# A change to a kernel

A Trainium2 kernel in raw Bass. Each change is traced through the code before it is run; then its result is given, and at the end why.

## The inputs

From the reference program:

~~~python
kernel_name = 'mk_vit_tower_d1_tok_img768_r4_48a25b'
~~~

The reference program's inputs, by name, type and shape:

~~~text
x: float32 [64, 3, 96, 96]
L0_tok_conv_w: float32 [192, 3, 16, 16]
L0_tok_conv_b: float32 [192]
L0_tok_pos_table: float32 [1024, 192]
L0_attn_Wq: float32 [192, 192]
L0_attn_Wk: float32 [192, 192]
L0_attn_bk: float32 [192]
L0_attn_Wv: float32 [192, 192]
L0_attn_bv: float32 [192]
L0_attn_gq: float32 [192]
L0_attn_gk: float32 [192]
L0_attn_Wo: float32 [192, 192]
L0_attn_bo: float32 [192]
L0_ffn_Ws: float32 [192, 9]
L0_ffn_bs: float32 [9]
L0_ffn_W1: float32 [9, 192, 768]
L0_ffn_b1: float32 [9, 768]
L0_ffn_W2: float32 [9, 768, 192]
L0_ffn_b2: float32 [9, 192]
~~~

## The kernel

This version passes the check below. Parts that the changes do not touch are left out, as marked.

~~~python
from contextlib import ExitStack
import concourse.bass as bass
from concourse import mybir
F32 = mybir.dt.float32
I32 = mybir.dt.int32
ALU = mybir.AluOpType
ACT = mybir.ActivationFunctionType
AX = mybir.AxisListType
P = 128
IMAGES, CHANNELS, SIDE = 64, 3, 96
PATCH = 16
GRID = SIDE // PATCH
SEQ = GRID * GRID
TOKENS = IMAGES * SEQ
TILES = TOKENS // P
D = 192
DB = D - P
# ... lines 18 to 21 left out
TRIPLE = 3
TRIPLES = HEADS // TRIPLE
TW = TRIPLE * HD
OROWS = P - HD
CLEARED = 10
DFF = 768
FC = DFF // P
FH = DFF // 2
# ... lines 30 to 36 stand in the diff
FOUR = 4
FOURS = IMAGES // FOUR
FT = FOUR * SEQ
K3 = TRIPLE * SEQ
MB = 2 * FOUR
NP = 2 * MB
NS = NP * SEQ
NK = 2 * FOUR * K3
# ... lines 45 to 56 left out
RING = 4
TE = TILES * EXPERTS
# ... lines 59 to 75 left out
def placed(table, s, place):
    found = [t for t, at in table.items() if at == (s, place)]
    return found[0] if found else None
def placed_before(table, s, place=0):
    return len([t for t, at in table.items() if at < (s, place)])
TURNED = {}
for _s in range(STEPS):
    for _kind, _t in (("x", at_step(_s, XT_AT, TILES)), ("qk", at_step(_s, QKT_AT, TILES)),
                      ("y", placed(XN2_PLACE, _s, 0)), ("y", placed(XN2_PLACE, _s, 1))):
# ... lines 85 to 91 stand in the diff
        def sb(name, cols, dt=F32):
            return ctx.enter_context(nc.sbuf_tensor(name, [P, cols], dt))
        def sem(name):
            return ctx.enter_context(nc.semaphore(name))
        def psum(name, banks=1):
            return ctx.enter_context(nc.psum_tensor(name, [P, banks * 512], F32))
        conv_bank, turn_bank, qk_bank, vo_bank = (psum(n) for n in ("conv_bank", "turn_bank", "qk_bank", "vo_bank"))
        score_banks = psum("score_banks", 2)
# ... lines 100 to 110 stand in the diff
        CST = sb("CST", NCONST)
        WO = sb("WO", 2 * D)
        WR = sb("WR", 2 * EXPERTS)
        BS = sb("BS", EXPERTS)
        NEGHALF = sb("NEGHALF", 2)
        LOG = sb("LOG", TE)
        KEEP1 = sb("KEEP1", TILES)
# ... lines 118 to 136 stand in the diff
            assert marks[0] <= ARENA_COLS, marks
            return ARENA[:, a:a + n]
        PT = [cut(KC * P) for _ in range(2)]
        CW = cut(KC * D)
        WQKV = [cut(3 * D) for _ in range(2)]
        XN = [cut(D) for _ in range(2)]
        QKN = [cut(4 * P) for _ in range(2)]
        VST = [cut(D) for _ in range(2)]
        XT = [cut(2 * P) for _ in range(2)]
        V2 = [cut(FOUR * D) for _ in range(2)]
        VS = [cut(FOUR * TRIPLES * DB) for _ in range(2)]
# ... lines 148 to 159 stand in the diff
        R2 = [sb(f"R2{i}", TRIPLE * NP) for i in range(2)]
        GAIN = sb("GAIN", 4)
        HM = sb("HM", TRIPLE)
        PM = sb("PM", TRIPLE)
        GM = sb("GM", 2 * TRIPLE)
        STH = sb("STH", 6)
        STH2 = sb("STH2", 6)
        STQK = sb("STQK", 12)
        MVH = [sb(f"MVH{i}", 2) for i in range(2)]
        MVH2 = [sb(f"MVH2{i}", 2) for i in range(2)]
        MVQK = [sb(f"MVQK{i}", 4) for i in range(2)]
# ... lines 171 to 198 left out
        common_w_in = sem("common_w_in")
# ... lines 200 to 212 left out
        h_plus_xn = sem("h_plus_xn")
# ... lines 214 to 218 left out
        v_stored = [sem(f"v_stored{i}") for i in range(2)]
# ... lines 220 to 235 left out
        pv_done = sem("pv_done")
# ... lines 237 to 244 left out
        ffn_xt = sem("ffn_xt")
        f1_done = sem("f1_done")
        gelu_done = sem("gelu_done")
# ... lines 248 to 255 stand in the diff
        log_copied = sem("log_copied")
        rt = sem("rt")
# ... lines 258 to 263 stand in the diff
        zeroed = sem("zeroed")
        packed_zeroed = sem("packed_zeroed")
        scattered = sem("scattered")
        xr_in = [sem(f"xr_in{i}") for i in range(RING)]
# ... lines 268 to 270 left out
        y_added = [sem(f"y_added{i}") for i in range(RING)]
# ... lines 272 to 277 left out
        def _(sp):
# ... lines 279 to 287 left out
            for rows, n in ((slice(0, P), P), (slice(P, D + 1), DB + 1)):
                w = WQKV[rows.start // P][0:n]
                sp.dma_start(w[:, 0:D], w_qkv[rows, 0:D]).then_inc(qkv_w_in, 16)
                sp.dma_start(w[:, D:D + P], w_qkv[rows, D + DB:2 * D]).then_inc(qkv_w_in, 16)
                sp.dma_start(w[:, D + P:2 * D], w_qkv[rows, D:D + DB]).then_inc(qkv_w_in, 16)
                sp.dma_start(w[:, 2 * D:3 * D], w_qkv[rows, 2 * D:3 * D]).then_inc(qkv_w_in, 16)
# ... lines 294 to 297 left out
            def store_v(t):
                sp.wait_ge(v_copied, t + 1)
                sp.dma_start(v_dram[t * P:(t + 1) * P], VST[t % 2]).then_inc(v_stored[t % 2], 16)
            def load_v2(q):
                n = tiles_for(q)
                sp.wait_ge(v_stored[0], 16 * ((n + 1) // 2))
                sp.wait_ge(v_stored[1], 16 * (n // 2))
                if q >= 2:
                    sp.wait_ge(vs_ready, q - 1)
# ... lines 307 to 317 stand in the diff
            def load_gains():
                sp.wait_ge(cleared, CLEARED)
                for j, g in enumerate((gq, gk)):
                    for t in range(TRIPLES):
                        b, c = t % 2, t // 2
                        sp.dma_start(GAIN[b * DB:b * DB + TW, 2 * j + c:2 * j + c + 1], g[t * TW:(t + 1) * TW]).then_inc(gains_in, 16)
            def load_mixer():
                for t in range(TRIPLES):
                    b, c = t % 2, t // 2
                    sp.dma_start(WO[b * DB:b * DB + TW, c * D:(c + 1) * D], w_o[t * TW:(t + 1) * TW]).then_inc(mixer_w_in, 16)
                sp.dma_start(WO[OROWS:OROWS + 1, D:2 * D], w_o[D:D + 1]).then_inc(mixer_w_in, 16)
                sp.dma_start(WR[:, 0:EXPERTS], w_router[0:P]).then_inc(mixer_w_in, 16)
                sp.dma_start(WR[0:DB, EXPERTS:2 * EXPERTS], w_router[P:D]).then_inc(mixer_w_in, 16)
                sp.dma_start(BS[:], w_router[D:D + 1].to_broadcast([P, EXPERTS])).then_inc(mixer_w_in, 16)
                sp.dma_start(IDS[:], ids).then_inc(mixer_w_in, 16)
                sp.dma_start(B1[0:EXPERTS * FC, :], w1_rest[DB:DB + 1, :].rearrange("o (n p) -> (o n) p", p=P)).then_inc(b1_in, 16)
            for s in range(STEPS):
# ... lines 335 to 341 left out
                kv, k2, ke = at_step(s, PROJECT_AT + 2, TILES), at_step(s, SPREAD_AT + 2, FOURS), at_step(s, 9, EXPERTS)
                if kv is not None:
                    store_v(kv)
# ... lines 345 to 351 stand in the diff
                if ke == EXPERTS - 1:
                    sp.dma_start(B2[:], b2).then_inc(expert_w_in, 16)
            def store_base(t):
                sp.wait_ge(base_ready, t + 1)
                sp.dma_start(out[t * P:t * P + P], BASE[t % 4]).then_inc(out_stored[t % 4], 16)
            def load_group(n):
# ... lines 358 to 391 stand in the diff
            def conv(t):
                if t == 0:
                    pe.wait_ge(conv_w_in, 16)
# ... lines 395 to 399 left out
                for c in range(KC):
                    last = pe.matmul(conv_bank[:, 0:D], PT[t % 2][:, c * P:c * P + P], CW[:, c * D:c * D + D],
                                     start=c == 0, stop=c == KC - 1)
                last.then_inc(conv_done, 1)
            def transpose_tile(src, dst):
                pe.transpose(dst[:, 0:P], src[:, 0:P], ident)
                return pe.transpose(dst[0:DB, P:2 * P], src[:, P:D], ident)
            def turn_bank_free(kind, t):
                if TURNED[kind, t] > 1:
                    pe.wait_ge(taken, TURNED[kind, t] - 1)
# ... lines 410 to 415 left out
            def transpose_qk(t):
                pe.wait_ge(qk_normed, t + 1)
                turn_bank_free("qk", t)
                for j in range(4):
                    last = pe.transpose(turn_bank[:, j * P:j * P + P], QKN[t % 2][:, j * P:j * P + P], ident)
# ... lines 421 to 442 left out
            def scores(q):
# ... lines 444 to 448 left out
                for c in range(2):
                    for n in range(FOUR):
                        to = (n * 2 + c) * SEQ
                        m = c * FOUR + n
                        for b in range(2):
                            rows = slice(b * DB, b * DB + TW)
                            image = c * TOKENS + q * FT + n * SEQ
                            last = pe.matmul(half(score_banks, b)[0:K3, to:to + SEQ], KR[q % 2][rows, m * K3:(m + 1) * K3],
                                             QK[rows, image:image + SEQ], start=True, stop=True)
                last.then_inc(scores_done, 1)
            def weigh_v(q):
# ... lines 460 to 464 left out
                for c in range(2):
                    for n in range(FOUR):
                        for b in range(2):
                            at = (n * TRIPLES + 2 * c + b) * DB
                            m = b * MB + n * 2 + c
                            col = O_COL + c * FT + n * SEQ
                            last = pe.matmul(vo_bank[b * DB:b * DB + DB, col:col + SEQ], VS[q % 2][0:K3, at:at + DB],
# ... lines 472 to 483 left out
            def route(t):
# ... lines 485 to 493 left out
                to = logits_of(t)
                pe.matmul(to, x[:, 0:P], WR[:, 0:EXPERTS], start=True, stop=False)
                pe.matmul(to, x[0:DB, P:2 * P], WR[0:DB, EXPERTS:2 * EXPERTS], start=False, stop=True).then_inc(router_done, 1)
            def up_wide(n, x, w, banks, guard):
                for c in range(FC):
                    g, at = c // (FC // 2), c % (FC // 2) * P
                    if guard is not None and at == 0:
                        pe.wait_ge(gelu_done, 2 * guard + 1 + g)
                    pe.matmul(half(banks, g)[:, at:at + P], w[:, c * P:c * P + P], x[:, 0:P],
                              start=at == 0, stop=False, skip_group_check=True)
            def up_rest(x, w, banks):
                for c in range(FC // 2):
                    at = c * P
                    for g in range(2):
                        rows = slice(g * DB, g * DB + DB)
                        last = pe.matmul(half(banks, g)[:, at:at + P], w[rows, DFF + at:DFF + at + P], x[rows, P:2 * P],
                                         start=False, stop=True, skip_group_check=True)
                        if c == FC // 2 - 1:
                            last.then_inc(f1_done, 1)
            def down(n, h, expert, to):
                for c in range(FC):
                    if c % (FC // 2) == 0:
                        pe.wait_ge(gelu_done, 2 * n + 1 + c // (FC // 2))
                    last = pe.matmul(to[:, 0:D], h[:, c * P:c * P + P], W2[:, bass.ds((expert * FC + c) * D, D)],
                                     start=c == 0, stop=c == FC - 1)
                last.then_inc(y_done, 1)
            def common_up(t):
                if t == 0:
                    pe.wait_ge(common_w_in, 16 * 4)
                    pe.wait_ge(qk_normed, UP_AT - PROJECT_AT)
                    pe.wait_ge(b1_ready, 1)
                elif t + DOWN_AT <= LATE_AT:
                    pe.wait_ge(y_used, t)
                pe.wait_ge(taken, TURNED["y", t])
                up_wide(t, xn2_turned(t), W1, up_banks, t - 1 if t >= 1 else None)
                up_rest(xn2_turned(t), W1, up_banks)
            def common_down(t):
                if t + DOWN_AT >= LATE_AT:
                    pe.wait_ge(s_shifted, FOURS)
                    pe.wait_ge(log_copied, placed_before(ROUTE_PLACE, t + DOWN_AT, 2))
                    if t + DOWN_AT - 2 >= LATE_AT:
                        pe.wait_ge(y_used, t - 1)
                down(t, HT[t % 2], 0, common_bank(t))
            def count_ranks():
                pe.wait_ge(chosen, 1)
                pe.wait_ge(h2_added, TILES)
                pe.wait_ge(qk_normed, TILES)
                onehot = RT[:, 0:TE]
                pe.matmul(conv_bank[:, 0:TE], const("before"), onehot, start=True, stop=True)
# ... lines 543 to 548 stand in the diff
                    pe.wait_ge(ffn_xt, n - 1)
                elif n == 1:
                    pe.wait_ge(groups_ready, 1)
                transpose_tile(XF[n % RING], vo_bank if n % 2 else turn_bank).then_inc(ffn_t_done, 1)
# ... lines 553 to 560 left out
            for s in range(LATE_AT):
                kc, kx, kp, kq = (at_step(s, a, TILES) for a in (0, XT_AT, PROJECT_AT, QKT_AT))
                ks, kv = at_step(s, SCORE_AT, FOURS), at_step(s, WEIGH_AT, FOURS)
# ... lines 564 to 579 left out
                if s == B1_AT:
                    pe.wait_ge(b1_in, 16)
                    pe.transpose(half(up_banks, 0)[:, 0:EXPERTS * FC], B1[0:EXPERTS * FC, :],
                                 ident[0:EXPERTS * FC, 0:EXPERTS * FC]).then_inc(b1_turned, 1)
# ... lines 584 to 591 left out
            for s in range(LATE_AT, STEPS):
# ... lines 593 to 599 left out
                if s == STEPS - 1:
                    for n in range(2):
                        transpose_group(n)
# ... lines 603 to 629 stand in the diff
                act.wait_ge(turned, TURNED["x", t])
                if t >= 2:
                    act.wait_ge(v_done, t - 1)
                act.activation(XT[t % 2][:, 0:P], turn_bank[:, 0:P], ACT.Copy)
                act.activation(XT[t % 2][0:DB, P:2 * P], turn_bank[0:DB, P:2 * P], ACT.Copy).then_inc(taken, 1)
            def copy_twice(dst, src):
                act.activation(dst[:, 0:P], src[:, 0:P], ACT.Copy)
                act.activation(dst[0:DB, P:2 * P], src[0:DB, P:2 * P], ACT.Copy)
                return act.activation(dst[DB:P, P:2 * P], src[0:DB, P:2 * P], ACT.Copy)
# ... lines 639 to 641 left out
            def copy_v(t):
                act.wait_ge(v_done, t + 1)
                if t >= 2:
                    act.wait_ge(v_stored[t % 2], 16 * (t // 2))
                act.activation(VST[t % 2], vo_bank[:, 0:D], ACT.Copy).then_inc(v_copied, 1)
            def copy_qk(t):
                act.wait_ge(turned, TURNED["qk", t])
                qk = QK[:, :].rearrange("p (j n) -> p j n", j=4)
                act.activation(qk[:, :, t * P:(t + 1) * P], turn_bank[:, 0:4 * P].rearrange("p (j n) -> p j n", j=4),
                               ACT.Copy).then_inc(taken, 1)
            def copy_o(q):
                act.wait_ge(pv_done, q + 1)
                o = QK[0:OROWS, 0:2 * TOKENS].rearrange("p (c n) -> p c n", c=2)
                act.activation(o[:, :, q * FT:(q + 1) * FT],
                               vo_bank[0:OROWS, O_COL:O_COL + 2 * FT].rearrange("p (c n) -> p c n", c=2),
                               ACT.Copy).then_inc(o_copied, 1)
# ... lines 658 to 660 left out
            def gelu(n, h, b1, banks, guard):
                for g in range(2):
                    act.wait_ge(f1_done, 2 * n + 1 + g)
                    if guard is not None and g == 0:
                        act.wait_ge(y_done, guard + 1)
                    for c in range(FC // 2):
                        to = g * FH + c * P
                        bias = g * (FC // 2) + c
                        last = act.activation(h[:, to:to + P], half(banks, g)[:, c * P:c * P + P], ACT.Gelu,
                                              bias=b1[:, bias:bias + 1])
                    last.then_inc(gelu_done, 1)
            for s in range(STEPS):
# ... lines 673 to 687 left out
                if s == B1_AT:
                    act.wait_ge(b1_turned, 1)
                    act.activation(B1T[:, :], half(up_banks, 0)[:, 0:EXPERTS * FC], ACT.Copy).then_inc(b1_ready, 1)
                if ku is not None:
                    gelu(ku, HT[ku % 2], B1T, up_banks, ku - 2 if ku >= 2 else None)
# ... lines 693 to 697 left out
                    copy_xn2(ky1)
                if ks is not None:
                    exp_scores(ks)
# ... lines 701 to 714 stand in the diff
                return dve.tensor_scalar(dst, src, mv[:, 0:1], rstd, ALU.subtract, ALU.mult)
            for par in range(2):
                dve.memset(XT[par][DB:DB + 1, P:2 * P], 1.0).then_inc(set_up, 1)
# ... lines 718 to 725 left out
            def normalise_x(t):
                dve.wait_ge(h_rstd, t + 1)
                if t >= 2:
                    dve.wait_ge(turned, TURNED["x", t - 2])
                    dve.wait_ge(h_plus_xn, t - 1)
                norm(XN[t % 2], H[:, t * D:(t + 1) * D], MVH[t % 2], RSH[t % 2][:, 0:1]).then_inc(xn_ready, 1)
            def normalise_qk(t):
# ... lines 733 to 736 left out
                for j in range(2):
                    padded = QKN[t % 2][:, 2 * j * P:2 * (j + 1) * P].rearrange("p (t w) -> p t w", t=TRIPLES)[:, :, 0:TW]
                    last = norm(padded, bank[:, j * D:j * D + D].rearrange("p (t w) -> p t w", t=TRIPLES),
                                MVQK[t % 2][:, 2 * j:2 * j + 2], RSQK[t % 2][:, j:j + 1])
                last.then_inc(qk_normed, 1)
# ... lines 742 to 753 left out
            def stats_qk(t):
                dve.wait_ge(qk_done, t + 1)
                bank = qk_of(t)
                for j in range(2):
                    last = dve.bn_stats(STQK[:, 6 * j:6 * j + 6], bank[:, j * D:j * D + D])
# ... lines 759 to 761 left out
                for j in range(2):
                    last = dve.bn_aggr(MVQK[t % 2][:, 2 * j:2 * j + 2], STQK[:, 6 * j:6 * j + 6])
                last.then_inc(qk_aggr, 1)
            def shift_scores(q):
                dve.wait_ge(scores_done, q + 1)
                if q >= 2:
                    dve.wait_ge(pv_done, q - 1)
# ... lines 769 to 771 left out
                dve.reduce_max(top, scored, axis=AX.X).then_inc(max_ready, 1)
                dve.wait_ge(max_ready, q + 1)
                dve.tensor_tensor(PR[q % 2][0:K3, :].rearrange("p (b m q) -> p b m q", b=2, q=SEQ), scored,
                                  top.unsqueeze(3).to_broadcast([K3, 2, MB, SEQ]), ALU.subtract).then_inc(s_shifted, 1)
            def denominators(q):
                dve.wait_ge(exp_done, q + 1)
                dve.reduce_sum(SM[0:K3, :], PR[q % 2][0:K3, :].rearrange("p (m q) -> p m q", q=SEQ), axis=AX.X).then_inc(denom, 1)
# ... lines 779 to 785 left out
                shape = [K3, 2, MB, TRIPLE]
                dve.tensor_tensor(R2[q % 2][0:K3, :].rearrange("p (m b h) -> p b m h", b=2, h=TRIPLE),
                                  RC[0:K3, :].rearrange("p (b m) -> p b m", b=2).unsqueeze(3).to_broadcast(shape),
# ... lines 789 to 794 stand in the diff
                dve.tensor_copy(PM[0:K3, 0:2], const("parity", K3)).then_inc(masks, 1)
                dve.reduce_sum(PM[0:K3, 2:3], const("parity", K3), axis=AX.X).then_inc(masks, 1)
                dve.wait_ge(masks, 3)
                dve.tensor_scalar(PM[0:K3, 2:3], PM[0:K3, 2:3], -1.0, 1.0, ALU.mult, ALU.add).then_inc(masks, 1)
                for c in range(2):
                    last = dve.tensor_scalar(GM[:, c * TRIPLE:(c + 1) * TRIPLE], HM[:, :], GAIN[:, c:c + 1],
                                             GAIN[:, 2 + c:3 + c], ALU.mult, ALU.mult)
                last.then_inc(gains_ready, 1)
            def add_o(t):
                dve.wait_ge(h_plus_xn, t + 1)
                dve.wait_ge(w_done, t + 1)
                h = H[:, t * D:(t + 1) * D]
                dve.tensor_tensor(h, conv_bank[:, 0:D], h, ALU.add).then_inc(h2_added, 1)
# ... lines 808 to 816 left out
            def copy_logits(t):
# ... lines 818 to 820 left out
                dve.tensor_tensor(LOG[:, t * EXPERTS:(t + 1) * EXPERTS], logits_of(t), BS[:, :],
                                  ALU.add).then_inc(log_copied, 1)
# ... lines 823 to 831 left out
            def then(ins):
                steps[0] += 1
                ins.then_inc(rt, 1)
                dve.wait_ge(rt, steps[0])
            def te(n):
                return RT[:, n * TE:n * TE + TE]
            def by_tile(ap):
                return ap.rearrange("p (t e) -> p t e", e=EXPERTS)
            def by_expert(ap):
                return ap.rearrange("p (e t) -> p e t", t=TILES)
# ... lines 842 to 847 left out
            def per_e(n):
                return SMALLE[:, n * EXPERTS:n * EXPERTS + EXPERTS]
            onehot, scratch, shifted, exped = te(0), te(1), te(2), te(3)
            top, total, prob, inverse, is0, keep, pick = (small(n) for n in range(7))
            counts, running, before = te(4), te(5), te(6)
            def choose():
                dve.wait_ge(log_copied, TILES)
                then(dve.reduce_max(top, by_tile(LOG[:, :]), axis=AX.X))
                dve.tensor_tensor(by_tile(shifted), by_tile(LOG[:, :]), over_e(top), ALU.subtract).then_inc(log_shifted, 1)
# ... lines 857 to 859 left out
                dve.tensor_tensor(by_tile(onehot), over_t(const("first")), over_e(pick), ALU.is_equal).then_inc(chosen, 1)
            def shares():
                dve.wait_ge(log_exp, 1)
                then(dve.reduce_sum(total, by_tile(exped), axis=AX.X))
                dve.tensor_copy(is0, by_tile(onehot)[:, :, 0])
                then(dve.reciprocal(prob, total))
                then(dve.tensor_tensor(inverse, prob, is0, ALU.mult))
                then(dve.tensor_tensor(SHARE[:, :], prob, inverse, ALU.subtract))
                rows = XN2[:, :].rearrange("p (t w) -> p t w", w=ROW)
                dve.tensor_copy(rows[:, :, D], SHARE[:, :])
                dve.tensor_copy(rows[:, :, D + 1].bitcast(I32), IDS[:, :]).then_inc(rows_tagged, 1)
            def kept():
                then(dve.reciprocal(inverse, prob))
                then(dve.tensor_tensor(inverse, prob, inverse, ALU.mult))
                then(dve.tensor_scalar(keep, prob, -1.0, 1.0, ALU.mult, ALU.add))
                then(dve.tensor_tensor(inverse, inverse, keep, ALU.subtract))
# ... lines 876 to 898 stand in the diff
                cmp = GCMP[0:1, :].rearrange("p (g e) -> p g e", e=EXPERTS)
                then(dve.tensor_tensor(cmp, per_e(1)[0:1, :].unsqueeze(1).to_broadcast([1, GROUPS, EXPERTS]),
                                       const("groups", 1).unsqueeze(2).to_broadcast([1, GROUPS, EXPERTS]), ALU.is_le))
# ... lines 902 to 912 stand in the diff
                dve.scalar_tensor_tensor(out=BASE[t % 4].rearrange("p (g n) -> p g n", g=2),
                                         in0=COMMON[:, :, t * (D // 2):(t + 1) * (D // 2)], scalar=KEEP1[:, t:t + 1],
                                         in1=H[:, t * D:t * D + D].rearrange("p (g n) -> p g n", g=2),
                                         op0=ALU.mult, op1=ALU.add).then_inc(base_ready, 1)
# ... lines 917 to 925 left out
            for s in range(LATE_AT):
                kx, kq, kc, kp = (at_step(s, a, TILES) for a in (XT_AT, QKT_AT, 0, PROJECT_AT))
                ks, kv = at_step(s, SCORE_AT, FOURS), at_step(s, WEIGH_AT, FOURS)
# ... lines 929 to 953 left out
            for s in range(LATE_AT, STEPS):
                if s == RANKS_AT:
                    shares()
                    slots()
                mixer(s, 0)
                mixer(s, 1)
# ... lines 960 to 969 stand in the diff
                    more = min(bases[0] + 4, s - DOWN_AT + 1)
# ... lines 971 to 993 stand in the diff
            pool.memset(ZERO[:, 0:D + 1], 0.0).then_inc(zeroed, 1)
            pool.memset(ZERO[:, D + 1:ROW].bitcast(I32), TOKENS).then_inc(zeroed, 1)
            def add_bias(t0, t1):
                h = H[:, t0 * D:t1 * D].rearrange("p (t d) -> p t d", d=D)
                pool.tensor_tensor(h, h, CB[:, :].unsqueeze(1).to_broadcast([P, t1 - t0, D]), ALU.add).then_inc(h_set, 1)
            pool.wait_ge(pos_in[0], 32)
            add_bias(0, 2)
            def inverse_root(var, eps_in, to, counted, eps_done, half_power, done, t):
                pool.wait_ge(counted, t + 1)
                ride(pool)
                pool.tensor_scalar(eps_in, var, EPS, None, ALU.add).then_inc(eps_done, 1)
                pool.wait_ge(eps_done, t + 1)
                pool.tensor_tensor(to, eps_in, half_power, ALU.pow).then_inc(done, 1)
            def add_x(t):
                pool.wait_ge(xn_ready, t + 1)
                h = H[:, t * D:(t + 1) * D]
                pool.tensor_tensor(h, h, XN[t % 2], ALU.add).then_inc(h_plus_xn, 1)
            def spread(q):
# ... lines 1012 to 1016 left out
                for c in range(2):
                    keys = QK[:, (2 + c) * TOKENS + q * FT:(2 + c) * TOKENS + (q + 1) * FT].rearrange("p (n k) -> p n k", k=SEQ)
                    shape = [P, FOUR, TRIPLE, SEQ]
                    last = pool.tensor_tensor(KR[q % 2][:, c * NK // 2:(c + 1) * NK // 2].rearrange("p (n h k) -> p n h k", h=TRIPLE, k=SEQ),
# ... lines 1021 to 1023 left out
            def share(q):
# ... lines 1025 to 1030 left out
                pool.tensor_tensor(VS[q % 2][0:K3, :].rearrange("p (m w) -> p m w", w=DB)[:, :, 0:TW].rearrange("p m (h d) -> p m h d", d=HD),
                                   V2[q % 2][0:K3, :].rearrange("p (m h d) -> p m h d", h=TRIPLE, d=HD),
                                   R2[q % 2][0:K3, :].rearrange("p (m h) -> p m h", h=TRIPLE).unsqueeze(3).to_broadcast([K3, NP, TRIPLE, HD]),
                                   ALU.mult).then_inc(vs_ready, 1)
            for s in range(STEPS):
# ... lines 1036 to 1054 left out
                    for part in (1, 2):
                        if t == ROW_PARTS[part][0]:
                            pool.wait_ge(pos_in[part], 16)
                    add_bias(t, t + 2)
# ... lines 1059 to 1076 stand in the diff
                                        YR[n % RING], None, bounds_check=TOKENS - 1, oob_is_err=False,
                                        compute_op=ALU.add).then_inc(y_added[n % RING], 16)
def _consts(np):
    c = np.zeros((P, NCONST), np.float32)
# ... lines 1081 to 1087 left out
    put("thresholds", np.arange(TILES) * P)
    put("groups", np.arange(GROUPS))
# ... lines 1090 to 1095 left out
def _position_rows(np):
    edges = np.arange(1.0 / POS_TABLE_SIDE, 1.0, 1.0 / POS_TABLE_SIDE, dtype=np.float32)
    at = np.searchsorted(edges, np.arange(0.0, 1.0 - 1e-06, 1.0 / GRID, dtype=np.float32), side="right")
    return (at[:, None] * POS_TABLE_SIDE + at).reshape(-1)
def kernel(**inputs):
# ... lines 1101 to 1114 left out
    w1 = g["L0_ffn_W1"].transpose(1, 0, 2).reshape(D, EXPERTS * DFF)
# ... lines 1116 to 1139 left out
~~~

## The check

Each version is built for the chip and then run in the instruction-level simulator with its race detector on. The run must end, and the outputs must be finite and agree with the reference within bounds. A version can fail by a data race, a semaphore race, a deadlock, NaN or inf, wrong values, a read of memory that it has not written, or a refusal by the build. The simulator fills memory that was never written with NaN and refuses most reads of bytes that still belong to an earlier tile.

## Change 1, to the kernel above

~~~diff
--- before.py
+++ after.py
@@ -30,7 +30,11 @@
 WCOLS = DFF + FH
 EXPERTS = 9
 EPS = 1e-5
-GROUPS = (TOKENS + (EXPERTS - 1) * (P - 1)) // P
+HALF = P // 2
+HALVES = (TOKENS + (EXPERTS - 1) * (HALF - 1)) // HALF
+PAIRS = (HALVES + 1) // 2
+GROUPS = 2 * PAIRS
+EXPERT_HALVES = TOKENS // HALF
 ROW = D + 2
 ROW_PARTS = ((0, 2), (2, 8), (8, TILES))
 BASES_FIRST = 12
@@ -85,7 +89,7 @@
         if _t is not None:
             TURNED[_kind, _t] = len(TURNED) + 1
 def vit_kernel(nc, patches, conv_w, conv_b, pos, w_qkv, w_o, gq, gk, w_router, w1, w1_rest, w2, b2, consts, ids, out):
-    packed = nc.dram_tensor("packed_tokens", (GROUPS * P, ROW), F32, kind="Internal").ap()
+    packed = nc.dram_tensor("packed_tokens", (PAIRS * P, ROW), F32, kind="Internal").ap()
     v_dram = nc.dram_tensor("v_rows", (TOKENS, D), F32, kind="Internal").ap()
     v_by_image = v_dram.rearrange("(n k) d -> k n d", k=SEQ)
     with ExitStack() as ctx:
@@ -100,11 +104,10 @@
         up_banks = psum("up_banks", 2)
         def half(banks, g):
             return banks[:, g * 512:(g + 1) * 512]
-        W1 = sb("W1", WCOLS)
         B1T = sb("B1T", EXPERTS * FC)
-        B1R = [sb(f"B1R{i}", FC) for i in range(RING)]
         B1 = sb("B1", P)
-        W2 = sb("W2", EXPERTS * FC * D)
+        W2_COLS = FC * D
+        W2 = sb("W2", EXPERTS * W2_COLS)
         B2 = sb("B2", EXPERTS * D)
         H = sb("H", TILES * D)
         QK = sb("QK", 4 * TOKENS)
@@ -118,19 +121,20 @@
         SHARE = sb("SHARE", TILES)
         SLOT = sb("SLOT", TILES, I32)
         IDS = sb("IDS", TILES, I32)
-        SLOT_ROWS = sb("SLOT_ROWS", 2 * GROUPS)
+        SLOT_ROWS = sb("SLOT_ROWS", 2 * PAIRS)
+        THRESHOLDS = sb("THRESHOLDS", EXPERT_HALVES)
+        CMP = sb("CMP", EXPERTS * EXPERT_HALVES)
         GROUP_EXPERT = sb("GROUP_EXPERT", GROUPS, I32)
         XN2 = sb("XN2", TILES * ROW)
         XN2T = sb("XN2T", TILES * 2 * P)
-        HT = [sb(f"HT{i}", DFF) for i in range(2)]
         RT = sb("RT", 7 * TE)
         ZERO = sb("ZERO", ROW)
         def const(name, rows=P):
             a, b = CONSTS[name]
             return CST[0:rows, a:b]
-        ARENA_COLS = 12608
+        ARENA_COLS = 12608 + WCOLS
         ARENA = sb("ARENA", ARENA_COLS)
-        marks = [0]
+        marks = [WCOLS]
         def cut(n):
             a = marks[0]
             marks[0] += n
@@ -148,12 +152,23 @@
         KR = [cut(NK) for _ in range(2)]
         PR = [cut(NS) for _ in range(2)]
         marks[0] = 0
-        W1R = [cut(WCOLS) for _ in range(RING)]
-        XTF = [cut(2 * P) for _ in range(RING)]
-        XF = [cut(ROW) for _ in range(RING)]
-        YR = [cut(D) for _ in range(RING)]
-        BASE = [cut(D) for _ in range(4)]
+        W1ALL = cut(EXPERTS * WCOLS)
+        W1 = W1ALL[:, 0:WCOLS]
+        HB = [cut(DFF) for _ in range(2)]
+        HT = [sb(f"HT{i}", DFF) for i in range(2)]
         HTR = HT + [cut(DFF) for _ in range(2)]
+        WUP = [XN2T[:, i * WCOLS:(i + 1) * WCOLS] for i in range(4)]
+        WDOWN = [XN2[:, i * W2_COLS:(i + 1) * W2_COLS] for i in range(2)]
+        marks[0] = 0
+        def cut_k(n):
+            a = 2 * TOKENS + marks[0]
+            marks[0] += n
+            assert marks[0] <= 2 * TOKENS, marks
+            return QK[:, a:a + n]
+        XTF = [cut_k(2 * P) for _ in range(RING)]
+        XF = [cut_k(ROW) for _ in range(RING)]
+        YR = [cut_k(D) for _ in range(RING)]
+        BASE = [cut_k(D) for _ in range(4)]
         MX = sb("MX", NP)
         SM = sb("SM", NP)
         RC = sb("RC", NP)
@@ -248,8 +263,12 @@
         b1_in = sem("b1_in")
         b1_turned = sem("b1_turned")
         b1_ready = sem("b1_ready")
-        w1_in = [sem(f"w1_in{i}") for i in range(RING)]
-        b1_copied = sem("b1_copied")
+        up_w_in = sem("up_w_in")
+        up_w_copied = [sem(f"up_w_copied{i}") for i in range(2)]
+        down_w_in = [sem(f"down_w_in{i}") for i in range(2)]
+        half_up_done = sem("half_up_done")
+        half_biased = sem("half_biased")
+        pair_gelu_done = sem("pair_gelu_done")
         y_done = sem("y_done")
         y_used = sem("y_used")
         router_done = sem("router_done")
@@ -258,6 +277,7 @@
         log_shifted = sem("log_shifted")
         log_exp = sem("log_exp")
         chosen = sem("chosen")
+        thresholds_set = sem("thresholds_set")
         ranks_done = sem("ranks_done")
         slots_ready = sem("slots_ready")
         groups_ready = sem("groups_ready")
@@ -307,11 +327,12 @@
                 for copy in range(TRIPLE):
                     sp.dma_start(V2[q % 2][copy * SEQ:copy * SEQ + SEQ, :].rearrange("p (n d) -> p n d", n=FOUR),
                                  v_by_image[:, q * FOUR:(q + 1) * FOUR, :]).then_inc(v2_in[q % 2], 16)
-            def load_up(dst, e, landed):
-                sp.dma_start(dst[:, 0:DFF], w1[:, bass.ds(e * DFF, DFF)]).then_inc(landed, 16)
+            def load_up(e0, e1, landed):
+                dst = W1ALL[:, e0 * WCOLS:e1 * WCOLS].rearrange("p (e n) -> p e n", n=WCOLS)
+                sp.dma_start(dst[:, :, 0:DFF], w1[:, e0 * DFF:e1 * DFF].rearrange("p (e n) -> p e n", n=DFF)).then_inc(landed, 16)
+                rest = w1_rest[0:DB, e0 * DFF:e1 * DFF].rearrange("p (e n) -> p e n", n=DFF)
                 for g in range(2):
-                    sp.dma_start(dst[g * DB:g * DB + DB, DFF:WCOLS],
-                                 w1_rest[0:DB, bass.ds(e * DFF + g * FH, FH)]).then_inc(landed, 16)
+                    sp.dma_start(dst[g * DB:g * DB + DB, :, DFF:WCOLS], rest[:, :, g * FH:(g + 1) * FH]).then_inc(landed, 16)
             def load_down(e, landed):
                 cols = slice(e * FC * D, (e + 1) * FC * D)
                 sp.dma_start(W2[:, cols], w2[:, cols]).then_inc(landed, 16)
@@ -345,7 +366,7 @@
                 if k2 is not None:
                     load_v2(k2)
                 if ke == 0:
-                    load_up(W1, 0, common_w_in)
+                    load_up(0, 1, common_w_in)
                     load_down(0, common_w_in)
                 elif ke is not None:
                     load_down(ke, expert_w_in)
@@ -358,34 +379,40 @@
                 if n >= RING:
                     sp.wait_ge(ffn_t_done, n - RING + 1)
                 sp.dma_start(XF[n % RING], packed[n * P:(n + 1) * P]).then_inc(xr_in[n % RING], 16)
-            def load_group_up(n):
-                if n >= RING:
-                    sp.wait_ge(f1_done, 2 * (TILES + n - RING + 1))
-                expert = sp.value_load(GROUP_EXPERT[0:1, n:n + 1], min_val=0, max_val=EXPERTS - 1)
-                load_up(W1R[n % RING], expert, w1_in[n % RING])
-            sp.wait_ge(groups_ready, 1)
-            for n in range(2):
-                load_group_up(n)
+            def load_down_weights(n):
+                if 2 * n + 1 < HALVES:
+                    if n >= 2:
+                        sp.wait_ge(y_done, TILES + 2 * (n - 1))
+                    expert = sp.value_load(GROUP_EXPERT[0:1, 2 * n + 1:2 * n + 2], min_val=0, max_val=EXPERTS - 1)
+                    sp.dma_start(WDOWN[n % 2], w2[:, bass.ds(expert * W2_COLS, W2_COLS)]).then_inc(down_w_in[n % 2], 16)
+            sp.wait_ge(pv_done, FOURS)
+            sp.wait_ge(h_plus_xn, TILES)
+            for r in range(2):
+                sp.wait_ge(v_stored[r], 16 * (TILES // 2))
+            for e in range(1, EXPERTS):
+                load_up(e, e + 1, up_w_in)
             for t in range(BASES_FIRST):
                 store_base(t)
-            for n in range(2, RING):
-                load_group_up(n)
             sp.wait_ge(scattered, 16 * TILES)
             for n in range(2):
                 load_group(n)
             sp.dma_start(SLOT_ROWS[:, :].rearrange("p (g w) -> p g w", w=2),
                          packed.rearrange("(g p) w -> p g w", p=P)[:, :, D:ROW]).then_inc(slot_rows_in, 16)
+            sp.wait_ge(groups_ready, 1)
+            for n in range(2):
+                load_down_weights(n)
             for n in range(2, RING):
                 load_group(n)
             for t in range(BASES_FIRST, TILES):
                 store_base(t)
-            for n in range(RING, GROUPS):
-                load_group(n)
-                load_group_up(n)
+            for n in range(2, PAIRS):
+                if n >= RING:
+                    load_group(n)
+                load_down_weights(n)
             for ring4 in range(4):
                 sp.wait_ge(out_stored[ring4], 16 * len(range(ring4, TILES, 4)))
             for r in range(RING):
-                sp.wait_ge(y_added[r], 16 * len(range(r, GROUPS, RING)))
+                sp.wait_ge(y_added[r], 16 * len(range(r, PAIRS, RING)))
         @block.tensor
         def _(pe):
             ident = const("ident")
@@ -543,6 +570,8 @@
                 pe.matmul(qk_bank[:, 0:TE], const("ones"), onehot, start=True, stop=True).then_inc(ranks_done, 1)
             def group_banks(n):
                 return score_banks if n % 2 else up_banks
+            def halves_of(n):
+                return range(2 if 2 * n + 1 < HALVES else 1)
             def transpose_group(n):
                 pe.wait_ge(xr_in[n % RING], 16 * (n // RING + 1))
                 if n >= 2:
@@ -603,27 +632,57 @@
                 common_down(kd)
             pe.wait_ge(groups_ready, 1)
             pe.wait_ge(expert_w_in, 16 * EXPERTS)
-            def group_up(ns):
-                for n in ns:
-                    pe.wait_ge(w1_in[n % RING], 48 * (n // RING + 1))
-                    pe.wait_ge(ffn_xt, n + 1)
-                    if n == 1:
-                        pe.wait_ge(y_used, TILES)
-                    up_wide(TILES + n, XTF[n % RING], W1R[n % RING], group_banks(n), TILES + n - 2 if n != 1 else None)
-                for n in ns:
-                    up_rest(XTF[n % RING], W1R[n % RING], group_banks(n))
+            def group_up(n):
+                pe.wait_ge(ffn_xt, n + 1)
+                if n == 0:
+                    pe.wait_ge(gelu_done, 2 * TILES)
+                elif n == 1:
+                    pe.wait_ge(y_used, TILES)
+                else:
+                    pe.wait_ge(half_biased, 2 * (n - 1))
+                banks, x = group_banks(n), XTF[n % RING]
+                for h in halves_of(n):
+                    pe.wait_ge(up_w_copied[h], n + 1)
+                    for c in range(FC):
+                        g, at = c // (FC // 2), c % (FC // 2) * P
+                        for b in range(2):
+                            pe.matmul(half(banks, g)[b * HALF:(b + 1) * HALF, at + h * HALF:at + (h + 1) * HALF],
+                                      WUP[n % 2 * 2 + h][:, c * P + b * HALF:c * P + (b + 1) * HALF], x[:, h * HALF:(h + 1) * HALF],
+                                      start=h == 0 and at == 0, stop=False, skip_group_check=True)
+                for h in halves_of(n):
+                    for c in range(FC // 2):
+                        at = c * P
+                        for b in range(2):
+                            for g in range(2):
+                                rows = slice(g * DB, g * DB + DB)
+                                last = pe.matmul(half(banks, g)[b * HALF:(b + 1) * HALF, at + h * HALF:at + (h + 1) * HALF],
+                                                 WUP[n % 2 * 2 + h][rows, DFF + at + b * HALF:DFF + at + (b + 1) * HALF],
+                                                 x[rows, P + h * HALF:P + (h + 1) * HALF],
+                                                 start=False, stop=True, skip_group_check=True)
+                                if c == FC // 2 - 1 and b == 1:
+                                    last.then_inc(half_up_done, 1)
             def group_down(n):
-                expert = pe.value_load(GROUP_EXPERT[0:1, n:n + 1], min_val=0, max_val=EXPERTS - 1)
+                expert = pe.value_load(GROUP_EXPERT[0:1, 2 * n:2 * n + 1], min_val=0, max_val=EXPERTS - 1)
                 if n >= 2:
-                    pe.wait_ge(y_used, TILES + n - 1)
-                down(TILES + n, HTR[n % RING], expert, qk_bank if n % 2 else conv_bank)
-            for n in range(GROUPS):
-                if n + 2 < GROUPS:
+                    pe.wait_ge(y_used, TILES + 2 * (n - 1))
+                pe.wait_ge(pair_gelu_done, n + 1)
+                if 2 * n + 1 < HALVES:
+                    pe.wait_ge(down_w_in[n % 2], 16 * (n // 2 + 1))
+                to = qk_bank if n % 2 else conv_bank
+                for c in range(FC):
+                    for h in halves_of(n):
+                        w = WDOWN[n % 2][:, c * D:(c + 1) * D] if h else W2[:, bass.ds((expert * FC + c) * D, D)]
+                        last = pe.matmul(to[h * HALF:(h + 1) * HALF, 0:D], HTR[n % RING][:, c * P + h * HALF:c * P + (h + 1) * HALF],
+                                         w, start=c == 0, stop=c == FC - 1)
+                        if c == FC - 1:
+                            last.then_inc(y_done, 1)
+            for n in range(PAIRS):
+                if n + 2 < PAIRS:
                     transpose_group(n + 2)
-                group_up((n,))
+                group_up(n)
                 if n >= 1:
                     group_down(n - 1)
-            group_down(GROUPS - 1)
+            group_down(PAIRS - 1)
         @block.scalar
         def _(act):
             def copy_xt(t):
@@ -701,14 +760,28 @@
             def copy_group(n):
                 act.wait_ge(ffn_t_done, n + 1)
                 copy_twice(XTF[n % RING], vo_bank if n % 2 else turn_bank).then_inc(ffn_xt, 1)
+            def copy_up_weights(n):
+                if 2 * n + 1 < HALVES:
+                    expert = act.value_load(GROUP_EXPERT[0:1, 2 * n + 1:2 * n + 2], min_val=0, max_val=EXPERTS - 1)
+                    if n >= 2:
+                        act.wait_ge(half_up_done, 4 * (n - 1))
+                    act.activation(WUP[n % 2 * 2 + 1], W1ALL[:, bass.ds(expert * WCOLS, WCOLS)], ACT.Copy).then_inc(up_w_copied[1], 1)
+            act.wait_ge(groups_ready, 1)
+            act.wait_ge(up_w_in, 48 * (EXPERTS - 1))
             for n in range(2):
                 copy_group(n)
-            for n in range(GROUPS):
-                if n + 2 < GROUPS:
+                copy_up_weights(n)
+            for n in range(PAIRS):
+                if n + 2 < PAIRS:
                     copy_group(n + 2)
-                act.wait_ge(b1_copied, n + 1)
-                gelu(TILES + n, HTR[n % RING], B1R[n % RING], score_banks if n % 2 else up_banks,
-                     TILES + n - RING if n >= RING else (TILES - 1 if n < 2 else None))
+                act.wait_ge(half_biased, min(2 * n + 2, HALVES))
+                if n >= RING:
+                    act.wait_ge(y_done, TILES + 2 * (n - RING + 1))
+                elif n < 2:
+                    act.wait_ge(y_done, TILES)
+                act.activation(HTR[n % RING][:, 0:DFF], HB[n % 2][:, 0:DFF], ACT.Gelu).then_inc(pair_gelu_done, 1)
+                if n + 2 < PAIRS:
+                    copy_up_weights(n + 2)
         @block.vector
         def _(dve):
             def norm(dst, src, mv, rstd):
@@ -789,6 +862,8 @@
                                   PM[0:K3, :].unsqueeze(1).unsqueeze(1).to_broadcast(shape), ALU.mult).then_inc(denom, 1)
             def make_masks():
                 dve.wait_ge(consts_in, 16)
+                dve.tensor_scalar(THRESHOLDS[:, :], const("groups")[:, 0:EXPERT_HALVES], float(HALF), None,
+                                  ALU.mult).then_inc(thresholds_set, 1)
                 dve.wait_ge(gains_in, 128)
                 heads = const("heads_a")
                 dve.tensor_tensor(HM[:, :], heads[:, 0:TRIPLE], heads[:, DB // HD:DB // HD + TRIPLE], ALU.add).then_inc(masks, 1)
@@ -876,23 +951,26 @@
                 then(dve.tensor_tensor(inverse, inverse, is0, ALU.mult))
                 then(dve.tensor_tensor(KEEP1[:, :], keep, inverse, ALU.add))
             def slots():
+                dve.wait_ge(thresholds_set, 1)
                 dve.wait_ge(ranks_done, 1)
                 then(dve.tensor_copy(by_expert(counts), qk_bank[:, 0:TE].rearrange("p (t e) -> p e t", e=EXPERTS)))
                 then(dve.tensor_tensor_scan(running, const("keep"), counts, 0.0, ALU.mult, ALU.add))
                 then(dve.tensor_tensor(before, running, counts, ALU.subtract))
-                then(dve.tensor_tensor(by_expert(scratch), by_expert(running)[:, :, TILES - 1].unsqueeze(2).to_broadcast([P, EXPERTS, TILES]),
-                                       const("thresholds").unsqueeze(1).to_broadcast([P, EXPERTS, TILES]), ALU.is_gt))
-                then(dve.reduce_sum(per_e(0), by_expert(scratch), axis=AX.X))
+                over = CMP[:, :].rearrange("p (e j) -> p e j", j=EXPERT_HALVES)
+                shape = [P, EXPERTS, EXPERT_HALVES]
+                then(dve.tensor_tensor(over, by_expert(running)[:, :, TILES - 1].unsqueeze(2).to_broadcast(shape),
+                                       THRESHOLDS[:, :].unsqueeze(1).to_broadcast(shape), ALU.is_gt))
+                then(dve.reduce_sum(per_e(0), over, axis=AX.X))
                 then(dve.memset(per_e(0)[:, 0:1], 0.0))
                 then(dve.tensor_tensor_scan(per_e(1), const("ones")[:, 0:EXPERTS], per_e(0), 0.0, ALU.mult, ALU.add))
                 then(dve.tensor_tensor(per_e(2), per_e(1), per_e(0), ALU.subtract))
-                then(dve.tensor_scalar(per_e(3), per_e(2), float(P), None, ALU.mult))
+                then(dve.tensor_scalar(per_e(3), per_e(2), float(HALF), None, ALU.mult))
                 then(dve.tensor_tensor(by_expert(before), by_expert(before), per_e(3).unsqueeze(2).to_broadcast([P, EXPERTS, TILES]), ALU.add))
                 then(dve.tensor_tensor(by_tile(scratch), conv_bank[:, 0:TE].rearrange("p (t e) -> p t e", e=EXPERTS),
                                        before.rearrange("p (e t) -> p t e", t=TILES), ALU.add))
                 then(dve.tensor_tensor(scratch, scratch, onehot, ALU.mult))
                 then(dve.reduce_sum(top, by_tile(scratch), axis=AX.X))
-                then(dve.tensor_scalar(pick, by_tile(onehot)[:, :, 0], float(GROUPS * P), None, ALU.mult))
+                then(dve.tensor_scalar(pick, by_tile(onehot)[:, :, 0], float(PAIRS * P), None, ALU.mult))
                 then(dve.tensor_tensor(top, top, pick, ALU.add))
                 dve.tensor_copy(SLOT[:, :], top).then_inc(slots_ready, 1)
             def group_experts():
@@ -902,11 +980,6 @@
                 then(dve.reduce_sum(SMALL[0:1, 8 * TILES:8 * TILES + GROUPS], cmp, axis=AX.X))
                 dve.tensor_scalar(GROUP_EXPERT[0:1, :], SMALL[0:1, 8 * TILES:8 * TILES + GROUPS], float(EXPERTS - 1), None,
                                   ALU.min).then_inc(groups_ready, 1)
-            def copy_b1(n):
-                expert = dve.value_load(GROUP_EXPERT[0:1, n:n + 1], min_val=0, max_val=EXPERTS - 1)
-                if n >= RING:
-                    dve.wait_ge(gelu_done, 2 * (TILES + n - RING + 1))
-                dve.tensor_copy(B1R[n % RING][:, :], B1T[:, bass.ds(expert * FC, FC)]).then_inc(b1_copied, 1)
             def base(t):
                 if t >= 4:
                     dve.wait_ge(out_stored[t % 4], 16 * (t // 4))
@@ -960,10 +1033,6 @@
                 add_common(s - DOWN_AT)
                 if s == RANKS_AT:
                     group_experts()
-                    dve.wait_ge(groups_ready, 1)
-                    dve.wait_ge(b1_ready, 1)
-                    for n in range(2):
-                        copy_b1(n)
                     kept()
                 if s > RANKS_AT:
                     dve.wait_ge(y_used, s - DOWN_AT + 1)
@@ -971,23 +1040,54 @@
                     for t in range(bases[0], more):
                         base(t)
                     bases[0] = more
-            for n in range(2, RING):
-                copy_b1(n)
+            dve.wait_ge(b1_ready, 1)
+            def dve_expert(n, h):
+                return dve.value_load(GROUP_EXPERT[0:1, 2 * n + h:2 * n + h + 1], min_val=0, max_val=EXPERTS - 1)
+            def halves_of(n):
+                return range(2 if 2 * n + 1 < HALVES else 1)
+            def copy_up_weights(n):
+                expert = dve_expert(n, 0)
+                if n >= 2:
+                    dve.wait_ge(half_up_done, 4 * (n - 1))
+                dve.tensor_copy(WUP[n % 2 * 2], W1ALL[:, bass.ds(expert * WCOLS, WCOLS)]).then_inc(up_w_copied[0], 1)
+            def add_b1(n):
+                for h in halves_of(n):
+                    expert = dve_expert(n, h)
+                    dve.wait_ge(half_up_done, min(4 * n + 4, 2 * HALVES))
+                    if n >= 2 and h == 0:
+                        dve.wait_ge(pair_gelu_done, n - 1)
+                    banks = (score_banks if n % 2 else up_banks)[:, :].rearrange("p (g w) -> p g w", g=2)[:, :, 0:FH]
+                    shape = [P, 2, FC // 2, HALF]
+                    bias = B1T[:, bass.ds(expert * FC, FC)].rearrange("p (g c) -> p g c", g=2)
+                    dve.tensor_tensor(HB[n % 2].rearrange("p (g c k) -> p g c k", g=2, k=P)[:, :, :, h * HALF:(h + 1) * HALF],
+                                      banks.rearrange("p g (c k) -> p g c k", k=P)[:, :, :, h * HALF:(h + 1) * HALF],
+                                      bias.unsqueeze(3).to_broadcast(shape), ALU.add).then_inc(half_biased, 1)
             def add_group(n):
-                expert = dve.value_load(GROUP_EXPERT[0:1, n:n + 1], min_val=0, max_val=EXPERTS - 1)
-                dve.wait_ge(y_done, TILES + n + 1)
-                if n >= RING:
-                    dve.wait_ge(y_added[n % RING], 16 * (n // RING))
+                y = YR[n % RING]
+                for h in halves_of(n):
+                    rows = slice(h * HALF, (h + 1) * HALF)
+                    expert = dve_expert(n, h)
+                    dve.wait_ge(y_done, TILES + 2 * n + h + 1)
+                    if n >= RING and h == 0:
+                        dve.wait_ge(y_added[n % RING], 16 * (n // RING))
+                    dve.tensor_tensor(y[rows], (qk_bank if n % 2 else conv_bank)[rows, 0:D],
+                                      B2[rows, bass.ds(expert * D, D)], ALU.add).then_inc(y_used, 1)
                 if n == 0:
                     dve.wait_ge(slot_rows_in, 16)
-                y = YR[n % RING]
-                dve.tensor_tensor(y, (qk_bank if n % 2 else conv_bank)[:, 0:D], B2[:, bass.ds(expert * D, D)], ALU.add).then_inc(y_used, 1)
-                dve.wait_ge(y_used, TILES + n + 1)
+                dve.wait_ge(y_used, TILES + min(2 * n + 2, HALVES))
                 dve.tensor_scalar(y, y, SLOT_ROWS[:, 2 * n:2 * n + 1], None, ALU.mult).then_inc(y_scaled, 1)
-            for n in range(GROUPS):
-                add_group(n)
-                if n + RING < GROUPS:
-                    copy_b1(n + RING)
+            dve.wait_ge(groups_ready, 1)
+            dve.wait_ge(up_w_in, 48 * (EXPERTS - 1))
+            dve.wait_ge(f1_done, 2 * TILES)
+            for n in range(2):
+                copy_up_weights(n)
+            for n in range(PAIRS):
+                add_b1(n)
+                if n + 2 < PAIRS:
+                    copy_up_weights(n + 2)
+                if n >= 1:
+                    add_group(n - 1)
+            add_group(PAIRS - 1)
         @block.gpsimd
         def _(pool):
             pool.memset(NEGHALF[:, :], -0.5).then_inc(zeroed, 1)
@@ -1059,18 +1159,18 @@
                 if s == ZERO_AT:
                     pool.wait_ge(zeroed, 3)
                     pool.dma_start(packed.rearrange("(g p) d -> p g d", p=P),
-                                   ZERO[:, :].unsqueeze(1).to_broadcast([P, GROUPS, ROW])).then_inc(packed_zeroed, 16)
+                                   ZERO[:, :].unsqueeze(1).to_broadcast([P, PAIRS, ROW])).then_inc(packed_zeroed, 16)
             pool.wait_ge(packed_zeroed, 16)
             pool.wait_ge(slots_ready, 1)
             pool.wait_ge(rows_tagged, 1)
             for t in range(TILES):
                 pool.indirect_dma_start(packed, bass.IndirectOffsetOnAxis(ap=SLOT[:, t:t + 1], axis=0),
                                         xn2_row(t), None,
-                                        bounds_check=GROUPS * P - 1, oob_is_err=False).then_inc(scattered, 16)
+                                        bounds_check=PAIRS * P - 1, oob_is_err=False).then_inc(scattered, 16)
             pool.wait_ge(slot_rows_in, 16)
             for ring4 in range(4):
                 pool.wait_ge(out_stored[ring4], 16 * len(range(ring4, TILES, 4)))
-            for n in range(GROUPS):
+            for n in range(PAIRS):
                 pool.wait_ge(y_scaled, n + 1)
                 ride(pool)
                 pool.indirect_dma_start(out, bass.IndirectOffsetOnAxis(ap=SLOT_ROWS[:, 2 * n + 1:2 * n + 2].bitcast(I32), axis=0),
~~~

### Trace

1. The hunks, in order.
 - Constants: HALVES, PAIRS, GROUPS = 2·PAIRS, EXPERT_HALVES; `packed` gets PAIRS·P rows.
 - SBUF: W1 and HT move, B1R goes, THRESHOLDS and CMP come. ARENA grows by WCOLS and W1ALL, HB lie in it. WUP lies over XN2T, WDOWN over XN2, and XTF, XF, YR, BASE over the upper half of QK.
 - Semaphores: up_w_in, up_w_copied, down_w_in, half_up_done, half_biased, pair_gelu_done, thresholds_set.
 - SP: loads all experts' up weights, and per-pair down weights through `load_down_weights`.
 - PE: `group_up` and `group_down` by 64-token halves.
 - ACT and DVE: copy up weights; DVE adds the bias; ACT takes the Gelu from HB; `slots` uses 64-row units.
 - Pool: PAIRS in place of GROUPS.

2. Sizes. TOKENS = 64·36 = 2304, TILES = 18. HALVES = (2304 + 8·63)//64 = 2808//64 = 43, PAIRS = 22, GROUPS = 44, EXPERT_HALVES = 36. The eight routed experts need at most 43 halves, and `packed` has 2816 rows, so every slot fits. Expert 0 is shifted by 2816, past `bounds_check=PAIRS * P - 1`. THRESHOLDS runs 0 to 35·64, so `is_gt` counts ceil(count/64). That closes.

3. Does the aliasing fit? WCOLS = 768 + 384 = 1152, so four WUP take 4608 = 18·256 columns of XN2T exactly. WDOWN takes 2304 of XN2's 18·194 = 3492. W1ALL takes 10368, HB 1536 and the two HTR 1536, in total 13440 of 13760. `cut_k` gives 1024 + 776 + 768 + 768 = 3336 of 4608. All fit. The SBUF growth is near 2 KiB and the whole total cannot be formed, since several allocations are left out.

4. Are the old bytes dead when overwritten?
 - W1ALL loads follow `sp.wait_ge(pv_done, FOURS)`, `h_plus_xn` at TILES and both `v_stored` counts; these cover VS, V2, QKN, XT, XN and VST.
 - WDOWN loads follow `sp.wait_ge(scattered, 16 * TILES)`, the last reader of XN2.
 - WUP on DVE follows `dve.wait_ge(f1_done, 2 * TILES)`; ACT has passed the same f1_done counts in its common `gelu` calls, and groups_ready lies behind all routing.
 - Where COMMON lies is left out, so its overlap with the upper half of QK cannot be judged.

5. Is the half-wise accumulation legal? In `group_up`, `start=h == 0 and at == 0` fires once per bank g and per 64-partition block b. The Trainium skill's PSUM page says that such a matmul clears the bits of the bank over the quadrants it writes. So b = 0 clears quadrants 0 and 1 and b = 1 clears 2 and 3, and half 1's first writes overwrite. The rest matmuls use row tile g only into bank g, so two row tiles never meet in a bank. In `group_down` each h starts its own quadrants, and DVE reading rows 0 to 63 while PE ends rows 64 to 127 is on different quadrants. That closes.

6. Counts. half_up_done gains 4 per full pair and 2 for pair 21, which makes 86 = 2·HALVES, matching `min(4 * n + 4, 2 * HALVES)`. half_biased ends at 43. up_w_in ends at 8·48 = 384, the awaited value. y_done gains 18 from the common tiles, then one per half, so 20 after pair 0 and 22 after pair 1.

7. Do the PE loop and the SP loop feed each other? PE runs:
 `if n + 2 < PAIRS: transpose_group(n + 2)`, then `group_up(n)`, then `group_down(n - 1)`.
 SP, with RING = 4, has issued groups 0 to 3 and down weights 0 and 1 before its last loop, which is:
 `for n in range(2, PAIRS): if n >= RING: load_group(n)`, then `load_down_weights(n)`.
 First trips of PE: n = 0 transposes group 2 and runs up(0). n = 1 transposes group 3, runs up(1) and down(0); y_done becomes 20.
 SP at n = 2 loads no group, and waits in `sp.wait_ge(y_done, TILES + 2 * (n - 1))` for 18 + 2 = 20, which is met.

8. SP at n = 3 again loads no group, since 3 < RING, and 2·3 + 1 = 7 < 43, so it waits for y_done ≥ 18 + 4 = 22. That needs both halves of pair 1, meaning `group_down(1)`, which PE runs at the end of its trip n = 2.
 PE's trip n = 2 opens with `transpose_group(4)`, which waits `pe.wait_ge(xr_in[n % RING], 16 * (n // RING + 1))`, that is xr_in[0] ≥ 32. Group 0's load gave 16. The other 16 come only from `load_group(4)`, which SP issues at n = 4, after its n = 3 wait.
 So SP waits for PE's down(1), and PE waits for SP's load of group 4.

9. Can anything break that cycle? `load_group` is the printed source of xr_in and is called for groups 0 and 1, then `range(2, RING)`, then this loop. y_done is raised by `down` for the 18 common tiles and by `group_down`. The common tiles are exhausted at 18, because `down` is no longer called for groups. PE takes its instructions in program order, so down(1) cannot pass the wait in transpose_group(4). The other engines cannot help: ACT's `copy_group(4)` waits on ffn_t_done ≥ 5, and DVE's `add_group(1)` waits on y_done. In the removed SP loop, `load_group_up` waited on f1_done of group n - RING, which PE reached without needing the group being loaded; the new wait reaches only two pairs back.

10. Remaining places, briefly. HB reuse is held by pair_gelu_done at n - 1. HTR reuse is held by y_done at TILES + 2·(n - 3). Bank reuse in `group_up` is held by half_biased at 2·(n - 1). XTF[n % 4] is rewritten only after transpose n, which PE runs after up(n - 3). No earlier fault shows: the matmul partitions start at 0 or 64, and DVE's bias read has four dims with a single PSUM input.

11. Weighing: the cycle of steps 7 and 8 depends on no timing and is reached at the third pair on every schedule. The unseen position of COMMON is only a possible fault. The forecast is that the run stops with SP waiting for y_done = 22 and PE waiting for xr_in[0] = 32, a deadlock.

Verdict before the run: it deadlocks (chance of passing: 3 in 100).

### Result

The version deadlocked.

~~~text
DeadlockException: Deadlock detected!
simulate(): machine quiescent with 9 timeline(s) still parked — deadlock:
  Core 0: PE waits for SP, SP waits for PE.
  Core 0: PE is stuck at I-2677 (EventSemaphore, just before kernel.py:432): xr_in0 (Sem186) is 16 and must be >= 32. SP I-392 (DMACopy, kernel.py:381) would add 16, but comes 5 instructions after I-378, where SP is stuck; 4 more instructions would add to it.
  Core 0: SP is stuck at I-378 (TensorLoad, kernel.py:386): y_done (Sem171) is 20 and must be >= 22. PE I-2801 (Matmult, kernel.py:675) would add 1, but comes 72 instructions after I-2677, where PE is stuck; 40 more instructions would add to it.
  Core 0: PL is stuck at I-9736 (EventSemaphore, just before kernel.py:1176): y_scaled (Sem192) is 1 and must be >= 2. DVE I-7520 (TensorScalarPtr, kernel.py:1078) would add 1, but comes 23 instructions after I-7441, where DVE is stuck; 20 more instructions would add to it.
  Core 0: DVE is stuck at I-7441 (EventSemaphore, just before kernel.py:1062): half_up_done (Sem168) is 8 and must be >= 12. PE I-2718 (Matmult, kernel.py:658) would add 1, but comes 38 instructions after I-2677, where PE is stuck; 77 more instructions would add to it.
  Core 0: ACT is stuck at I-5818 (Activation, kernel.py:695): ffn_t_done (Sem156) is 4 and must be >= 5. PE I-2679 (Matmult, kernel
~~~

## Trying a fix

Step 8 found this cycle: SP I-378 holds y_done at 20 of 22 in `load_down_weights(3)`, while PE I-2677 holds xr_in0 at 16 of 32 for `load_group(4)`. SP must issue each load of group n + 2 before the down weights of pair n.

~~~diff
--- before.py
+++ after.py
@@ -407,6 +407,6 @@
                 store_base(t)
             for n in range(2, PAIRS):
-                if n >= RING:
-                    load_group(n)
+                if n + 2 < PAIRS:
+                    load_group(n + 2)
                 load_down_weights(n)
             for ring4 in range(4):
~~~

Groups 4 to 21 are still loaded once each. At n, `load_group(n + 2)` needs ffn_t_done at n - 1, and the weight wait needs pair n - 2, whose trip transposes at most group n + 1, already loaded. XF and WDOWN keep their guards, and no space is added. The main risk is a fault hidden in later pairs, above all the last one, with its single half; its counts of 43 and 86 close. Chance of passing: 88 in 100.

The patched version passed the check.

The run confirms that the reordered loads end the cycle and that no later pair fails the check; the patched version was not run on a chip. The patch cures the fault. "SP must issue each load of group n + 2" overstates it: group n + 1, loaded in the same place where `n + 1 >= RING` and n + 1 < PAIRS, would do. The load's own wait, ffn_t_done at n - 1, is implied by the weight wait behind it, so no overlap and no part of the change is given up.

## Why change 1 failed

The rule, from the code: SP's weight wait at n needs the end of PE's trip n - 1, and that trip opens by transposing group n + 1. The load of group n + 1 therefore has to stand ahead of the wait. In the passing kernel `load_group_up` followed the same `load_group(n)`, but waited on `f1_done` of group n - RING, which needs groups only up to n - 2.

The hang page of the Trainium skill lists unsatisfiable waits as a cause, so a chip would likely hang too (not run).

The trace in hindsight. The forecast was right, and by the true cause; steps 7 and 8 decided it and hold. Step 9's side prediction, ACT waiting for ffn_t_done ≥ 5, is printed as well. The `add_group(1)` wait that step 9 names for DVE is not the one printed: DVE is parked earlier, in `add_b1(2)`, at half_up_done 8 of 12, which also waits on PE and leaves the cycle as it is. Step 3 left the space total open and step 4 left COMMON's position open because the lines are omitted. The patched version keeps both layouts, so the build has room and the check reports no overlap; where COMMON lies still rests on left-out lines.

To carry over. When a load loop gains a wait on a consumer's later progress, write down which item the consumer must already have received to reach that count, and check that this item is issued before the wait on every trip, beginning with the first trip whose item the ring's prefill does not cover (here the trip n = 3, which needs group 4).
